# A change to a kernel

A Trainium2 kernel in raw Bass. Each change is traced through the code before it is run; then its result is given, and at the end why.

## The inputs

From the reference program:

~~~python
kernel_name = 'mk_decoder_postln_d1_seqx_r8_73bae4'
~~~

The reference program's inputs, by name, type and shape:

~~~text
x: float32 [8, 56, 128]
ctx_768: float32 [8, 1500, 96]
L0_attn_Wq: float32 [128, 128]
L0_attn_Wk: float32 [128, 128]
L0_attn_Wv: float32 [128, 128]
L0_attn_Wo: float32 [128, 128]
L0_attn_bo: float32 [128]
L0_attn_proj: float32 [16, 32, 8]
L0_xattn_Wq: float32 [128, 1024]
L0_xattn_Wk: float32 [96, 1024]
L0_xattn_Wv: float32 [96, 1024]
L0_xattn_Wo: float32 [1024, 128]
L0_xattn_bo: float32 [128]
L0_ffn_w_gate: int32 [384, 128]
L0_ffn_w_up: int32 [384, 128]
L0_ffn_w_down: int32 [128, 384]
~~~

## The kernel

This version passes the check below. Parts that the changes do not touch are left out, as marked.

~~~python
from contextlib import ExitStack
import concourse.bass as bass
from concourse import mybir
F32 = mybir.dt.float32
F32R = mybir.dt.float32r
I32 = mybir.dt.int32
ALU = mybir.AluOpType
ACT = mybir.ActivationFunctionType
AX = mybir.AxisListType
B, S, D = 8, 56, 128
SLOT = 64
PAIRS = B // 2
H = 16
DK = D // H
M = 32
G = 4
HG = H // G
KVW = HG * DK + HG
SELF_EPS = 1e-6
C, NCTX = 96, 1500
KT, KP = 12, 125
XD = 64
Q = H * S
QH = Q // 2
QT = Q // 128
KC = NCTX // 3
TU = 4
TW = NCTX // TU
HID = 384
HC = HID // 128
# ... lines 31 to 51 stand in the diff
PACKED = [(0, 0, 96, 0, 0), (1, 64, 32, 0, 96), (1, 0, 64, 1, 0), (2, 0, 64, 1, 64), (2, 64, 32, 2, 96), (3, 0, 96, 2, 0)]
MOVED = [move for move in PACKED if move[0] in (1, 2)]
PREP_SLOTS = 26
OUT_SLOTS = 6
def program(nc, x, ctx_in, sWq, sWk, sWv, sWo, sbo, proj, xWq, xWk, xWv, xWo, xbo, w_gate, w_up, w_down, out):
    with ExitStack() as stack:
        def sb(name, shape, dt=F32):
            return stack.enter_context(nc.sbuf_tensor(name, shape, dt))
        def ps(name, shape):
            return stack.enter_context(nc.psum_tensor(name, shape, F32))
        def sem(name):
            return stack.enter_context(nc.semaphore(name))
# ... lines 64 to 80 left out
        stats1 = sb("stats1", [128, PAIRS, 6])
        mv1 = sb("mv1", [128, PAIRS, 2])
        ve1 = sb("ve1", [128, PAIRS])
# ... lines 84 to 98 stand in the diff
        sums = sb("sums", [SUM_P, Q // SUM_P])
        rsums = sb("rsums", [SUM_P, Q // SUM_P])
        u_norm = sb("u_norm", [128, OUT_K, 2, SLOT])
# ... lines 102 to 112 left out
        kv = early("kv", [128, PAIRS, G, 2, KVW])
        phiqT = early("phiqT", [128, PAIRS, G, 128])
# ... lines 115 to 126 left out
        proj_wide, projT, kq_scaled, kq_sq = [
            features_only.enter_context(nc.sbuf_tensor(name, shape, F32)) for name, shape in
            (("proj_wide", [128, G, H, DK]), ("projT", [128, 512]), ("kq_scaled", [128, 2, 512]), ("kq_sq", [128, 2, 512]))]
        features_only.close()
# ... lines 131 to 139 stand in the diff
        p_lo = [sb(f"p_lo{i}", [KP, Q], F32R) for i in range(3)]
        u = sb("u", [C + 1, Q])
# ... lines 142 to 144 left out
        x2 = sb("x2", [128, D])
        x2T = sb("x2T", [128, 128])
# ... lines 147 to 152 stand in the diff
        mx = [mx_pair[:, i, :] for i in range(2)]
        banks = [sc[0][:, 0, :], sc[0][:, 1, :], sc[1][:, 0, :], sc[1][:, 1, :],
                 acc[:, 0, :], acc[:, 1, :], mx[0], mx[1]]
        bank_pairs = [sc[0], sc[1], acc, mx_pair]
        PR = range(PAIRS)
# ... lines 158 to 211 left out
        BANK_OF = {name: bank for name, bank, _, _ in FILLS}
        FREED_BY = {}
        for n, (name, bank, _, _) in enumerate(FILLS):
# ... lines 215 to 245 left out
        DVE_SETUP = [
# ... lines 247 to 255 left out
            ("qh", (0, 0)), ("ctx", 2), ("qh", (1, 1)), ("qh", (1, 0)), ("max", 0), ("max", 1), ("max", 2),
            ("max", 3), ("max", 4), ("max", 5), ("max", 6), ("max", 7), ("max", 10), ("max", 8), ("max", 9),
# ... lines 258 to 264 stand in the diff
        ORDER = {"act": ACT_SETUP, "dve": DVE_SETUP, "pool": POOL_SETUP, "pe": PE_SETUP}
        COUNT = {e: {n: i + 1 for i, n in enumerate(names)} for e, names in ORDER.items()}
        said = {e: 0 for e in ORDER}
        def done(engine, ins, name):
            assert ORDER[engine][said[engine]] == name, (engine, name, ORDER[engine][said[engine]])
            said[engine] += 1
            ins.then_inc(setup[engine], 1)
        def after(eng, engine, name):
            eng.wait_ge(setup[engine], COUNT[engine][name])
# ... lines 274 to 285 left out
        scores_ready = sem("scores_ready")
        phi_ready = sem("phi_ready")
        plo_ready = sem("plo_ready")
        pv_done = sem("pv_done")
        u_ready = sem("u_ready")
        mx_filled = sem("mx_filled")
        mx_freed = sem("mx_freed")
        cthi_ready = sem("cthi_ready")
        qhi_ready = sem("qhi_ready")
        qlo_ready = sem("qlo_ready")
        nathi_ready = sem("nathi_ready")
        nat_ready = sem("nat_ready")
# ... lines 298 to 303 stand in the diff
        rall_landed = sem("rall_landed")
        wvo_packed = sem("wvo_packed")
        moves_ready = sem("moves_ready")
        moved = sem("moved")
        unorm_ready = sem("unorm_ready")
# ... lines 309 to 316 left out
        last_scores = sem("last_scores")
        last_hi = sem("last_hi")
        last_lo = sem("last_lo")
        last_pv = sem("last_pv")
# ... lines 321 to 324 left out
        def slots(plan):
            n, number = 0, {}
# ... lines 327 to 339 left out
        def wait(eng, s, value):
            if isinstance(value, int) and value <= 0:
                return
            eng.wait_ge(s, value)
# ... lines 344 to 346 left out
        def _(sp):
            by_pairs = x.rearrange("(j p) i d -> p i j d", p=2)
            heads_of = proj.rearrange("(g l) m d -> l m g d", g=G)
            sp.dma_start(x_in[0:S, :, :], by_pairs[0]).then_inc(x_landed, 16)
            sp.dma_start(w_self[:, 1, :], sWk).then_inc(wkq_landed, 16)
# ... lines 352 to 355 left out
            sp.dma_start(w_self[:, 2, :], sWv).then_inc(wvo_landed, 16)
            sp.dma_start(w_self[:, 3, :], sWo).then_inc(wvo_landed, 16)
            sp.dma_start(wv_nat[:], xWv).then_inc(xv_landed, 16)
            sp.dma_start(wo_nat[:], xWo.rearrange("(n p) d -> p n d", p=128)).then_inc(xo_landed, 16)
            sp.dma_start(ctx_nat[:, 0], ctx_in[0].rearrange("(p t) c -> p t c", t=KT)).then_inc(ctx_landed[0], 16)
            after(sp, "dve", "x_zero")
            for par in range(2):
                sp.dma_start(x_sb[SLOT * par:SLOT * par + S, :, :], by_pairs[par]).then_inc(x_again, 16)
            for dst, bias in ((sbo_sb, sbo), (xbo_sb, xbo)):
                sp.dma_start(dst[:], bias.rearrange("(a d) -> a d", a=1).broadcast_to([128, D])).then_inc(bias_landed, 16)
            sp.dma_start(ctx_nat[:, 1], ctx_in[1].rearrange("(p t) c -> p t c", t=KT)).then_inc(ctx_landed[1], 16)
            sp.dma_start(ffn_int[:, 0], w_gate.rearrange("(c p) d -> p c d", p=128)).then_inc(ffn_landed, 16)
            sp.dma_start(ffn_int[:, 1], w_up.rearrange("(c p) d -> p c d", p=128)).then_inc(ffn_landed, 16)
            sp.dma_start(ffn_int[:, 2], w_down.rearrange("p (c h) -> p c h", c=HC)).then_inc(ffn_landed, 16)
# ... lines 370 to 372 left out
            for r, row, rows, c, at in PACKED:
                sp.dma_start(wvo[at:at + rows, c::3, :], wvo_heads[row:row + rows, r::4, :]).then_inc(wvo_packed, 16)
# ... lines 375 to 386 stand in the diff
                sp.dma_start(sums[:], u[C:C + 1, :].rearrange("a (p n) -> a p n", p=SUM_P)).then_inc(sums_landed, 16)
                sp.wait_ge(rsums_ready, b + 1)
                sp.dma_start(rsum_dram.ap().rearrange("a (p n) -> (a p) n", p=SUM_P), rsums[:]).then_inc(rrow_landed, 16)
                sp.wait_ge(rrow_landed, 16 * (b + 1))
                sp.dma_start(rsum_all[:], rsum_dram.ap().broadcast_to([C, Q])).then_inc(rall_landed, 16)
                sp.wait_ge(moves_ready, b + 1)
# ... lines 393 to 398 stand in the diff
                work(2 * k, 0, True)
                work(2 * k + 1, 1, True)
            work(B - 2, 0, False)
            pairs_out = out.rearrange("(j p) i d -> p i j d", p=2)
            sp.wait_ge(out_steps, out_step(PAIRS - 2, "x3"))
# ... lines 404 to 406 left out
            sp.wait_ge(out_steps, out_step(PAIRS - 1, "x3"))
            sp.dma_start(pairs_out[0, :, PAIRS - 1], x3[0:S, PAIRS - 1, :]).then_inc(stored, 16)
            sp.wait_ge(stored, 64)
        @block.gpsimd
        def _(pool):
            def prepare():
# ... lines 413 to 421 left out
                done("pool", pool.affine_select(out=half_norm[:], in_=half_norm[:], compare_op=ALU.is_ge, fill=0.0,
                                                base=DK - 1, pattern=[[DK, H]], channel_multiplier=-1), "norm2")
# ... lines 424 to 426 left out
            def masks():
                for hl in range(HG):
                    rows = slice(M * hl, M * hl + M)
# ... lines 430 to 438 left out
            def clear_sums():
                done("pool", pool.memset(u_norm[:], 0.0), "unorm_zero")
                pool.memset(cn_hi[0][:, :, C:C + 1].bitcast(F32), 1.0)
# ... lines 442 to 449 stand in the diff
            def bias_x():
                pool.wait_ge(bias_landed, 32)
# ... lines 452 to 461 left out
            def split_queries(b, par):
                pool.wait_ge(qhi_ready, b + 1)
                if isinstance(b, int) and b == 0:
                    for i in range(2):
                        for half in range(2):
                            after(pool, "act", ("q0", (i, half)))
# ... lines 468 to 474 stand in the diff
                pool.wait_ge(ctx_landed[par], 16 * landing(b, par))
                pool.wait_ge(nathi_ready, b + 1)
# ... lines 477 to 480 left out
                last.then_inc(nat_ready, 1)
            def normalize(b, par):
# ... lines 483 to 491 left out
                last.then_inc(unorm_ready, 1)
# ... lines 493 to 499 left out
            pool.sem_inc(unorm_ready, 1)
# ... lines 501 to 515 left out
            first_rstd(0)
            first_rstd(2)
# ... lines 518 to 530 stand in the diff
            with pool.Fori(0, 3) as k:
                landing_of[0] = k + 2
# ... lines 533 to 544 left out
        def _(act):
# ... lines 546 to 554 left out
            def evacuate(dst, name, src, step=None, scale=1.0):
                after(act, "pe", name)
                done("act", act.activation(dst, src, ACT.Copy, scale=scale), step or name)
            def bank(name):
                return banks[BANK_OF[name]]
# ... lines 560 to 567 left out
            def values_copy():
                after(act, "pool", ("ones", 1))
                for par in range(2):
                    rows = slice(SLOT * par, SLOT * par + S)
                    src = bank("v").rearrange("p (j g c) -> p j g c", j=PAIRS, g=G)[rows]
                    evacuate(v_masked[rows, :, par, :, 0:HG * DK], "v", src, "v" if par else "v0")
            def weight_copy(w, i):
                dst = {"k": wkT, "v": wvT}[w]
                src = bank(("wT", (w, i)))[:, 0:4 * C].rearrange("p (n c) -> p n c", n=4)
                evacuate(dst[:, 4 * i:4 * i + 4, :], ("wT", (w, i)), src)
            def vo_copy(i, par):
                dst = wvo_heads[:, 8 * i:8 * i + 8, :].rearrange("p (n two) d -> p two n d", two=2)[:, par]
                src = bank(("wvo", (i, par)))[0:C, :].rearrange("p (n d) -> p n d", n=4)
                evacuate(dst, ("wvo", (i, par)), src)
            def ffn_copy(i):
                src = bank(("ffnT", i))[:, 0:HID].rearrange("p (c n) -> p c n", c=HC)
# ... lines 584 to 590 left out
            def x1_copy(j):
                src = bank(("x1T", j))[:, 0:128].rearrange("p (b s) -> p b s", b=2)[:, :, 0:S]
# ... lines 593 to 597 left out
            def pair_queries_copy(i):
                src = bank(("qp", i))[:, 0:8 * S].rearrange("p (n q) -> p n q", n=4)
# ... lines 600 to 606 stand in the diff
                evacuate(qp[:, n, 2 * S:], ("qr", n), bank(("qr", n))[:, 0:(B - 2) * S], scale=float(XD) ** -0.5)
            def other_heads_copy(n, par):
# ... lines 609 to 615 stand in the diff
                               ACT.Copy).then_inc(cthi_ready, 1)
            def context_rows_hi(b, par, landed):
                act.wait_ge(ctx_landed[par], 16 * landed)
# ... lines 619 to 633 stand in the diff
                act.activation(tanh_g[:], mx[at % 2][:, 0:HID], ACT.Tanh, scale=0.5).then_inc(tanh_ready, 1)
            def last_tile(g, t):
                act.wait_ge(plo_ready, g - 1)
                act.wait_ge(pv_done, g - 2)
                for half in range(2):
                    cols = slice(QH * half, QH * half + QH)
                    act.wait_ge(last_scores, half + 1)
                    act.activation(p_full[t % 2][:, cols], sc[t % 2][0:KP, half, 0:QH], ACT.Exp)
                    act.activation(p_hi[t % 3][:, cols], sc[t % 2][0:KP, half, 0:QH], ACT.Exp).then_inc(last_hi, 1)
            def work(b, par, base, prep, pair, landed):
                plan = ring_plan(prep, pair is not None)
                number = slots(plan)
                for t in range(KT):
                    g = KT * b + t
                    if isinstance(b, int) and g == KT * B - 1:
# ... lines 649 to 663 stand in the diff
                    if t == 1 and not (isinstance(b, int) and b == 0):
                        collect(b - 1)
# ... lines 666 to 739 left out
            other_heads_copy(1, 1)
            for unit in range(TU):
# ... lines 742 to 748 stand in the diff
                          x3[SLOT:SLOT + S, PAIRS - 1, :]).then_inc(stored, 16)
        @block.vector
        def _(dve):
            def bank(name):
                return banks[BANK_OF[name]]
# ... lines 754 to 768 left out
            def scaled(n, name):
                after(dve, "pe", name)
                done("dve", dve.tensor_scalar(kq_scaled[:, n], bank(name), float(DK) ** -0.5, None, ALU.mult), name)
            def context_lo(b, par, slot, unit):
# ... lines 773 to 779 stand in the diff
                xw = bank(("xw", (n, j))).rearrange("p (h m) -> p h m", h=H)
                done("dve", dve.tensor_reduce(feat_max[:, n, j], xw, AX.X, ALU.max), ("fmax", (n, j)))
# ... lines 782 to 797 left out
            def mask_kv(j):
                after(dve, "pool", ("mask", HG - 1))
                after(dve, "pe", ("kv", j))
                src = bank(("kv", j))[:, 0:G * 2 * KVW].rearrange("p (n c) -> p n c", c=KVW)
# ... lines 802 to 828 left out
            def layer_norm(j):
                after(dve, "pool", ("rstd", j))
                done("dve", dve.tensor_scalar(x1[:, j], bank(("self", j))[:, 0:D], mv1[:, j, 0:1], rstd1[:, j:j + 1],
                                              ALU.subtract, ALU.mult), ("x1", j))
# ... lines 833 to 839 stand in the diff
                dst = q_hi[0][0:C, :].rearrange("c (n two s) -> c two n s", two=2, s=S)[:, par, 4 * i:4 * i + 4]
                src = bank(("q0", (i, par)))[0:C, 0:8 * S].rearrange("c (n b s) -> c n b s", n=4, b=2)
                done("dve", dve.tensor_copy(dst, src[:, :, 0]), ("qh", (i, par)))
            def first_queries_done():
# ... lines 844 to 846 left out
                dve.sem_inc(qhi_ready, 1)
            def first_chunk_max(n):
                after(dve, "pe", ("max", n))
                part = max_part[:].rearrange("p j c -> p (j c)")[:, 2 * n:min(2 * n + 2, len(MAXES))]
                src = bank_pairs[BANK_OF[("max", n)] // 2][:, :, 0:KC] if n < CHUNK_PAIRS else bank(("max", n))[:, 0:KC]
# ... lines 852 to 866 left out
            def chunk_max(slot, at, j, c):
                dve.wait_ge(mx_filled, slot + 1)
                dve.tensor_reduce(max_part[:, j, c:c + 1], mx[at % 2][:, 0:KC], AX.X, ALU.max).then_inc(mx_freed, 1)
# ... lines 870 to 894 left out
            def output(what, pair, slot, at):
                src = mx[at % 2]
                dve.wait_ge(mx_filled, slot + 1)
                last_pair = isinstance(pair, int) and pair == PAIRS - 1
                if what == "out" and last_pair:
                    dve.sem_inc(out_steps, 1)
                    layer_norm_stats(pair, src[:, 0:D], "")
                elif what == "out":
                    step(pair, dve.tensor_tensor(y2[:], src[:, 0:D], x1b[:, pair, :], ALU.add), "y2")
                    dve.sem_inc(mx_freed, 1)
                    layer_norm_stats(pair, y2[:], "")
                if what == "x2T":
                    step(pair, dve.tensor_copy(x2T[:], src[:, 0:128]), "x2T")
                    dve.sem_inc(mx_freed, 1)
                if what == "gate":
                    dve.wait_ge(tanh_ready, pair + 1)
                    step(pair, dve.scalar_tensor_tensor(out=silu_g[:], in0=tanh_g[:], scalar=1.0, in1=src[:, 0:HID],
                                                        op0=ALU.add, op1=ALU.mult), "silu")
                    dve.sem_inc(mx_freed, 1)
                if what == "up":
                    step(pair, dve.scalar_tensor_tensor(out=hidT[:].rearrange("p c s -> p (c s)"), in0=silu_g[:],
                                                        scalar=0.5, in1=src[:, 0:HID], op0=ALU.mult, op1=ALU.mult), "hid")
                    dve.sem_inc(mx_freed, 1)
                if what == "down" and last_pair:
                    dve.sem_inc(out_steps, 1)
                    layer_norm_stats(pair, src[:, 0:D], "3")
                elif what == "down":
                    step(pair, dve.tensor_tensor(y2[:], src[:, 0:D], x2[:], ALU.add), "y3")
                    dve.sem_inc(mx_freed, 2)
                    layer_norm_stats(pair, y2[:], "3")
            def finish_norm(pair, dst, n, name, src=y2[:], freed=0):
                dve.wait_ge(rstd_ready, 2 * pair + n)
                step(pair, dve.tensor_scalar(dst, src, mv2[:, 0:1], rstd2[:], ALU.subtract, ALU.mult), name)
                if freed:
# ... lines 929 to 935 stand in the diff
                if prep:
                    if isinstance(b, int):
# ... lines 938 to 945 stand in the diff
                        (kind, what), at = plan[(t, p)], number[(t, p)]
                        if kind == "transpose":
                            context_lo(b + 1, 1 - par, base + at, what)
                        elif kind == "max":
                            chunk_max(base + at, at, *what)
                            if what == MAXES[-1]:
                                join_maxima(b + 1, base + at + 1)
                        elif kind == "maxrow":
# ... lines 954 to 959 stand in the diff
                        finish_norm(pair, x2[:], 1, "x2")
                if pair is not None:
# ... lines 962 to 1069 left out
        def _(pe):
# ... lines 1071 to 1074 left out
            def mm(dst, lhsT, rhs, start=True, stop=True):
                return pe.matmul(dst, lhsT, rhs, start=start, stop=stop, skip_group_check=True)
# ... lines 1077 to 1104 left out
            def features_of(n, j, half):
                rows = slice(64 * half, 64 * half + 64)
                cols = slice(256 * half, 256 * half + 256)
# ... lines 1108 to 1120 left out
            def weight_transposes(w, i):
                pe.wait_ge({"k": xk_landed, "v": xv_landed}[w], 16)
                src = {"k": wk_nat, "v": wv_nat}[w]
                dst = fill(("wT", (w, i)))
                for n in range(4):
                    cols = slice(128 * (4 * i + n), 128 * (4 * i + n) + 128)
# ... lines 1127 to 1141 left out
            def ring(slot):
                wait(pe, mx_freed, slot - 1)
            def context_transposes(b, par, slot, unit, landed):
                ring(slot)
                pe.wait_ge(ctx_landed[par], 16 * landed)
                for n in range(KT // TU):
# ... lines 1148 to 1159 stand in the diff
                pe.transpose(mx[at % 2][0:QT, 0:128], max_neg[:], ident[:]).then_inc(mx_filled, 1)
# ... lines 1161 to 1173 stand in the diff
                mm(dst, cn_hi[par][:, t], p_hi[t % 3][:, cols], t == 0, False)
                mm(dst, cn_lo[par][:, t], p_hi[t % 3][:, cols], False, False)
                last = mm(dst, cn_hi[par][:, t], p_lo[t % 3][:, cols], False, t == KT - 1)
                if half:
                    last.then_inc(pv_done, 1)
            def output(what, pair, slot, at):
                ring(slot)
                dst = mx[at % 2]
                if what == "out":
                    last_pair = isinstance(pair, int) and pair == PAIRS - 1
                    pe.wait_ge(unorm_ready, 2 * pair + (2 if last_pair else 3))
                    if last_pair:
                        mm(dst[:, 0:D], ident[:], x1b[:, pair], True, False)
                        pe.wait_ge(moved, 16 * len(MOVED) * (B - 1))
                    if not last_pair:
                        pe.wait_ge(wvo_packed, 16 * len(PACKED))
                        pe.wait_ge(moved, 16 * len(MOVED) * (2 * pair + 2))
                    for n in range(OUT_K):
                        half, c, k = n // 6, n % 6 // 2, n % 2
                        at = 6 * half + 3 * k + c
                        if last_pair and k == 0:
                            pe.wait_ge(last_norm, 6 * half + 2 * c + 2)
                        last = mm(dst[:, 0:D], u_norm[:, at].rearrange("c p s -> c (p s)"), wvo[:, at],
                                  n == 0 and not last_pair, n == OUT_K - 1)
                if what == "x2T":
                    pe.wait_ge(out_steps, out_step(pair, "x2"))
                    last = pe.transpose(dst[:, 0:128], x2[:], ident[:])
                if what in ("gate", "up"):
                    pe.wait_ge(out_steps, out_step(pair, "x2T"))
                    for c in range(HC):
                        last = mm(dst[:, 128 * c:128 * c + 128], ffnT[:, 0 if what == "gate" else 1, c], x2T[:])
                if what == "down":
                    last_pair = isinstance(pair, int) and pair == PAIRS - 1
                    if last_pair:
                        mm(dst[:, 0:D], ident[:], x2[:], True, False)
                    pe.wait_ge(out_steps, out_step(pair, "hid"))
                    for c in range(HC):
                        last = mm(dst[:, 0:D], hidT[:, c], ffnT[:, 2, c], c == 0 and not last_pair, c == HC - 1)
                last.then_inc(mx_filled, 2 if what == "down" else 1)
# ... lines 1213 to 1259 stand in the diff
                for n in range(KT // TU):
                    last = pe.transpose(dst[0:C, KP * n:KP * n + KP], ctx_nat[:, 0, 3 * unit + n], ident[0:KP, 0:KP])
# ... lines 1262 to 1286 left out
            def numerators(j):
# ... lines 1288 to 1290 left out
                for g in range(G):
                    for par in range(2):
                        rows = slice(SLOT * par, SLOT * par + SLOT)
# ... lines 1294 to 1493 left out
def kernel(**inputs):
# ... lines 1495 to 1500 left out
    for name in _INS:
        a = _np.ascontiguousarray(inputs[name])
        arrays[f"in_{name}_dram"] = a
        args.append(nc.dram_tensor(f"in_{name}_dram", a.shape, _mybir.dt.from_np(a.dtype), kind="ExternalInput").ap())
    for i, (shape, dtype) in enumerate(_OUTS):
        dt = _mybir.dt.from_np(_np.dtype(dtype))
        args.append(nc.dram_tensor(f"out_{i}_dram", shape, dt, kind="ExternalOutput").ap())
# ... lines 1508 to 1511 left out
~~~

## The check

Each version is built for the chip and then run in the instruction-level simulator with its race detector on. The run must end, and the outputs must be finite and agree with the reference within bounds. A version can fail by a data race, a semaphore race, a deadlock, NaN or inf, wrong values, a read of memory that it has not written, or a refusal by the build. The simulator fills memory that was never written with NaN and refuses most reads of bytes that still belong to an earlier tile. The race detector takes semaphore waits and drains, with what follows from them, as order. Queue order serves between TensorE's matmuls and transposes, except in the row-tile case below; on another engine it does not order a compute instruction's write after an earlier compute instruction's read, whatever the distance. It also counts as data races, when nothing orders them, two engines on one PSUM bank and 32-partition quadrant, reads included; two matmuls from different row tiles of one tiling mode into one bank and quadrant; and two Pool instructions in which different Q7 cores both read or both write the same 16 partitions, the cores being counted from each operand's start partition. A wait on an engine's compute instruction covers its earlier compute instructions. Most reads of SBUF or PSUM bytes last written under another tensor's name are refused, padding included.

## Change 1, to the kernel above

~~~diff
--- before.py
+++ after.py
@@ -31,21 +31,24 @@
 LN_EPS = 1e-5
 SUM_P = 112
 MAXES = [(j, c) for c in range(3) for j in range(QT)]
+LOW, HIGH = slice(0, 64), slice(64, 128)
+FIRST, SECOND_SUMS, SECOND, FIRST_SUMS, PLACES = 10, 20, 30, 40, 50
+MAX_PLACES = ([(2, FIRST), (2, FIRST_SUMS)] + [(t, p) for t in range(3, 8) for p in (FIRST, SECOND_SUMS, FIRST_SUMS)]
+              + [(t, p) for t in (8, 9) for p in (SECOND_SUMS, FIRST_SUMS)])
 def ring_plan(prep, output):
     plan = {}
     if prep:
-        for u, at in enumerate([(0, 0), (0, 2), (1, 0), (1, 2)]):
+        for u, at in enumerate([(0, 0), (0, 1), (1, 0), (1, 1)]):
             plan[at] = ("transpose", u)
-        places = sorted([(t, p) for t in range(2, 10) for p in (1, 3)] + [(t, 2) for t in range(2, 7)])
-        for at, what in zip(places, MAXES):
+        for at, what in zip(MAX_PLACES, MAXES):
             plan[at] = ("max", what)
-        plan[(10, 3)] = ("maxrow", None)
+        plan[(10, SECOND - 1)] = ("maxrow", None)
     if output:
-        plan[(7, 2)] = ("out", None)
-        plan[(9, 2)] = ("x2T", None)
-        plan[(10, 0)] = ("gate", None)
-        plan[(10, 1)] = ("up", None)
-        plan[(11, 2)] = ("down", None)
+        plan[(8, 0)] = ("out", None)
+        plan[(9, SECOND - 1)] = ("x2T", None)
+        plan[(10, SECOND - 3)] = ("gate", None)
+        plan[(10, SECOND - 2)] = ("up", None)
+        plan[(11, SECOND - 1)] = ("down", None)
     return plan
 CHUNK_PAIRS = len(MAXES) // 2
 OUT_K = C * H // 128
@@ -84,15 +87,15 @@
         rstd1 = sb("rstd1", [128, PAIRS])
         x1 = sb("x1", [128, PAIRS, D])
         x1b = sb("x1b", [128, PAIRS, D])
-        q_all = sb("q_all", [C, B, Q])
-        wvo_heads = q_all[:].rearrange("c b q -> c (b q)")[:, 4 * Q:4 * Q + H * D].rearrange("c (h d) -> c h d", d=D)
+        q_all = sb("q_all", [C + 1, B, Q])
+        wvo_heads = q_all[0:C].rearrange("c b q -> c (b q)")[:, 4 * Q:4 * Q + H * D].rearrange("c (h d) -> c h d", d=D)
         ctx_nat = sb("ctx_nat", [KP, 2, KT, C])
         cn_hi = [sb("cn_hi0", [KP, KT, C + 1], F32R)]
         cn_lo = [sb("cn_lo0", [KP, KT, C + 1], F32R)]
-        ct_hi = [sb("ct_hi0", [C + 1, NCTX], F32R)]
-        ct_lo = [sb("ct_lo0", [C, NCTX], F32R)]
+        ct_hi = [sb("ct_hi0", [128, NCTX], F32R)]
+        ct_lo = [sb("ct_lo0", [C + 1, NCTX], F32R)]
         q_hi = [sb("q_hi0", [C + 1, Q], F32R)]
-        q_lo = [sb("q_lo0", [C, Q], F32R)]
+        q_lo = [sb("q_lo0", [128, Q], F32R)]
         max_part = sb("max_part", [128, QT, 3])
         max_neg = sb("max_neg", [128, QT])
         max_row = sb("max_row", [QT, 128], F32R)
@@ -131,9 +134,11 @@
         qp = early("qp", [128, 8, B * S])
         x1T = early("x1T", [128, B * S])
         setup_only.close()
+        k_low = [sb("k_low0", [128, NCTX], F32R)]
+        q_low = [sb("q_low0", [128, QH], F32R)]
         for pair_of, name, shape in (
-                (cn_hi, "cn_hi1", [KP, KT, C + 1]), (cn_lo, "cn_lo1", [KP, KT, C + 1]), (ct_hi, "ct_hi1", [C + 1, NCTX]),
-                (ct_lo, "ct_lo1", [C, NCTX]), (q_hi, "q_hi1", [C + 1, Q]), (q_lo, "q_lo1", [C, Q])):
+                (cn_hi, "cn_hi1", [KP, KT, C + 1]), (cn_lo, "cn_lo1", [KP, KT, C + 1]), (ct_hi, "ct_hi1", [128, NCTX]),
+                (ct_lo, "ct_lo1", [C + 1, NCTX]), (q_hi, "q_hi1", [C + 1, Q]), (q_lo, "q_lo1", [128, Q])):
             pair_of.append(sb(name, shape, F32R))
         p_full = [sb(f"p_full{i}", [KP, Q]) for i in range(2)]
         p_hi = [sb(f"p_hi{i}", [KP, Q], F32R) for i in range(3)]
@@ -147,6 +152,8 @@
         tanh_g = sb("tanh_g", [128, HID])
         silu_g = sb("silu_g", [128, HID])
         hidT = sb("hidT", [128, HC, 128])
+        k_low.append(sb("k_low1", [128, NCTX], F32R))
+        q_low.append(sb("q_low1", [128, QH], F32R))
         sc = [ps(f"sc{i}", [128, 2, 512]) for i in range(2)]
         acc = ps("acc", [128, 2, 512])
         mx_pair = ps("mx", [128, 2, 512])
@@ -258,7 +265,7 @@
             "maxrow", "x1b"]
         POOL_SETUP = [
             "ident0", "ident", "norm0", "norm1", "norm2", "mask0", "v_zero", "minus_half", ("mask", 0),
-            ("mask", 1), ("mask", 2), ("mask", 3), ("ones", 0), ("ones", 1), "ones0", "unorm_zero",
+            ("mask", 1), ("mask", 2), ("mask", 3), ("ones", 0), ("ones", 1), "ones0", "q_zero", "unorm_zero",
             "ones_nat0", ("eps", 0), "xbias", ("eps", 2), ("eps", 1), ("ffn", 0), ("eps", 3), ("ffn", 1),
             ("ffn", 2), ("rstd", 0), ("rstd", 2), ("rstd", 1), ("rstd", 3), "ones_nat1", "ones1"]
         setup = {"act": sem("act_setup"), "dve": sem("dve_setup"), "pool": sem("pool_setup"), "pe": sem("pe_setup")}
@@ -298,6 +305,12 @@
         maxneg_ready = sem("maxneg_ready")
         maxrow_ready = sem("maxrow_ready")
         maxrow_landed = sem("maxrow_landed")
+        queries_copied = sem("queries_copied")
+        keys_begun = sem("keys_begun")
+        keys_copied = sem("keys_copied")
+        scores_begun = sem("scores_begun")
+        sums_begun = sem("sums_begun")
+        max_begun = sem("max_begun")
         sums_landed = sem("sums_landed")
         rsums_ready = sem("rsums_ready")
         rrow_landed = sem("rrow_landed")
@@ -375,12 +388,27 @@
             def place_maxima(par):
                 sp.dma_start(q_hi[par][C:C + 1, :].rearrange("a (j q) -> a j q", j=QT).bitcast(F32),
                              max_row[:, :].bitcast(F32)).then_inc(maxrow_landed, 16)
+            def copy_queries(par):
+                sp.dma_start(q_lo[par][C:128, :].bitcast(F32), q_hi[par][64:C, :].bitcast(F32)).then_inc(queries_copied, 16)
+                sp.dma_start(q_low[par][HIGH, :].bitcast(F32), q_hi[par][LOW, QH:Q].bitcast(F32)).then_inc(queries_copied, 16)
+            def copy_keys(par, units, copied):
+                keys = slice(TW * units[0], TW * (units[1] + 1))
+                sp.dma_start(ct_hi[par][C:128, keys].bitcast(F32), ct_hi[par][64:C, keys].bitcast(F32)).then_inc(copied, 16)
+            def copy_low_keys(par):
+                sp.dma_start(k_low[par][HIGH, :].bitcast(F32), ct_hi[par][LOW, :].bitcast(F32)).then_inc(keys_copied, 16)
             def work(b, par, load):
+                sp.wait_ge(qhi_ready, b + 2)
+                copy_queries(1 - par)
                 if load:
                     wait(sp, cthi_ready, TU * (b + 1))
                     wait(sp, nat_ready, b + 1)
                     src = ctx_in[b + 2].rearrange("(p t) c -> p t c", t=KT)
                     sp.dma_start(ctx_nat[:, par], src).then_inc(ctx_landed[par], 16)
+                sp.wait_ge(cthi_ready, TU * (b + 1) + 2)
+                copy_keys(1 - par, (0, 1), keys_begun)
+                sp.wait_ge(cthi_ready, TU * (b + 2))
+                copy_keys(1 - par, (2, 3), keys_copied)
+                copy_low_keys(1 - par)
                 sp.wait_ge(maxrow_ready, b + 2)
                 place_maxima(1 - par)
                 sp.wait_ge(u_ready, 2 * b + 2)
@@ -393,6 +421,14 @@
                 for r, row, rows, c, at in MOVED:
                     sp.dma_start(u_norm[at:at + rows, c::3, par, 0:S],
                                  u[row:row + rows, :].rearrange("c (k r i) -> c r k i", r=4, i=S)[:, r]).then_inc(moved, 16)
+            after(sp, "pe", ("kv", PAIRS - 1))
+            for unit in range(TU):
+                after(sp, "act", ("cthi", unit))
+            copy_keys(0, (0, 1), keys_begun)
+            copy_keys(0, (2, 3), keys_copied)
+            copy_low_keys(0)
+            sp.wait_ge(qhi_ready, 1)
+            copy_queries(0)
             sp.wait_ge(maxrow_ready, 1)
             place_maxima(0)
             with sp.Fori(0, 3) as k:
@@ -442,8 +478,10 @@
                 done("pool", pool.memset(cn_lo[0][:, :, C:C + 1].bitcast(F32), 0.0), "ones_nat0")
             def key_ones():
                 after(pool, "pool", POOL_SETUP[POOL_SETUP.index("ones0") - 1])
-                done("pool", pool.memset(ct_hi[0][C:C + 1, :].bitcast(F32), 1.0), "ones0")
+                done("pool", pool.memset(ct_lo[0][C:C + 1, :].bitcast(F32), 1.0), "ones0")
                 after(pool, "pool", "ones0")
+                done("pool", pool.memset(q_all[C:C + 1, 1:B], 0.0), "q_zero")
+                after(pool, "pool", "q_zero")
             def keys_eps(j):
                 after(pool, "act", ("exp", (0, j)))
                 done("pool", pool.tensor_scalar(phi[:, 0, j], phi[:, 0, j], SELF_EPS, None, ALU.add), ("eps", j))
@@ -468,7 +506,7 @@
                 pool.sem_inc(pool_waited, 1)
                 for n in range(4):
                     cols = slice(Q // 4 * n, Q // 4 * (n + 1))
-                    last = pool.tensor_tensor(q_lo[par][:, cols], q_all[:, b, cols], q_hi[par][0:C, cols].bitcast(F32),
+                    last = pool.tensor_tensor(q_lo[par][0:C, cols], q_all[0:C, b, cols], q_hi[par][0:C, cols].bitcast(F32),
                                               ALU.subtract)
                 last.then_inc(qlo_ready, 1)
             def split_context(b, par):
@@ -518,13 +556,13 @@
             first_rstd(1)
             first_rstd(3)
             split_queries(0, 0)
-            after(pool, "pe", ("kv", PAIRS - 1))
-            after(pool, "pe", ("phiqT", PAIRS - 1))
+            for j in PR:
+                after(pool, "pe", ("num", j))
             pool.memset(cn_hi[1][:, :, C:C + 1].bitcast(F32), 1.0)
             done("pool", pool.memset(cn_lo[1][:, :, C:C + 1].bitcast(F32), 0.0), "ones_nat1")
             after(pool, "pool", "ones_nat1")
             pool.wait_ge(qlo_ready, 1)
-            done("pool", pool.memset(ct_hi[1][C:C + 1, :].bitcast(F32), 1.0), "ones1")
+            done("pool", pool.memset(ct_lo[1][C:C + 1, :].bitcast(F32), 1.0), "ones1")
             after(pool, "pool", "ones1")
             split_queries(1, 1)
             split_context(1, 1)
@@ -600,7 +638,7 @@
                 evacuate(qp[:, 4 * i:4 * i + 4, 0:2 * S], ("qp", i), src, scale=float(XD) ** -0.5)
             def pair_heads_copy(i, par):
                 after(act, "dve", ("qh", (i, par)))
-                dst = q_all[:, 0:2].rearrange("c b (n two s) -> c two n b s", two=2, s=S)[:, par, 4 * i:4 * i + 4]
+                dst = q_all[0:C, 0:2].rearrange("c b (n two s) -> c two n b s", two=2, s=S)[:, par, 4 * i:4 * i + 4]
                 src = bank(("q0", (i, par)))[0:C, 0:8 * S].rearrange("c (n b s) -> c n b s", n=4, b=2)
                 evacuate(dst, ("q0", (i, par)), src)
             def other_queries_copy(n):
@@ -609,7 +647,7 @@
                 act.wait_ge(wvo_packed, 16 * len(PACKED))
                 h = 2 * n + par
                 src = bank(("qs", (n, par)))[0:C, 0:(B - 2) * S].rearrange("c (b s) -> c b s", b=B - 2)
-                evacuate(q_all[:, 2:B, S * h:S * h + S], ("qs", (n, par)), src)
+                evacuate(q_all[0:C, 2:B, S * h:S * h + S], ("qs", (n, par)), src)
             def context_hi(b, par, slot, unit):
                 act.wait_ge(mx_filled, slot + 1)
                 act.activation(ct_hi[par][0:C, TW * unit:TW * unit + TW], mx[unit % 2][0:C, 0:TW],
@@ -619,15 +657,16 @@
                 wait(act, pv_done, KT * (b - 1))
                 act.activation(cn_hi[par][:, :, 0:C], ctx_nat[:, par], ACT.Copy).then_inc(nathi_ready, 1)
             def collect(b):
-                last = isinstance(b, int) and b == B - 1
-                if not last:
-                    act.wait_ge(pv_done, KT * (b + 1))
+                act.wait_ge(pv_done, KT * (b + 1))
                 act.wait_ge(unorm_ready, b + 1)
                 if not (isinstance(b, int) and b == 0):
                     act.wait_ge(moved, 16 * len(MOVED) * b)
+                act.activation(u[:, 0:QH], acc[0:C + 1, 0, 0:QH], ACT.Copy).then_inc(u_ready, 1)
+            def collect_last():
+                act.wait_ge(unorm_ready, B)
+                act.wait_ge(moved, 16 * len(MOVED) * (B - 1))
                 for half in range(2):
-                    if last:
-                        act.wait_ge(last_pv, half + 1)
+                    act.wait_ge(last_pv, half + 1)
                     act.activation(u[:, QH * half:QH * half + QH], acc[0:C + 1, half, 0:QH], ACT.Copy).then_inc(u_ready, 1)
             def tanh(pair, slot, at):
                 act.wait_ge(mx_filled, slot + 1)
@@ -649,15 +688,14 @@
                         last_tile(g, t)
                         continue
                     if (t, 0) in plan and plan[(t, 0)][0] == "transpose":
-                        context_hi(b + 1, 1 - par, base + number[(t, 0)], plan[(t, 0)][1])
-                    if (t, 0) in plan and plan[(t, 0)][0] == "gate":
-                        tanh(pair, base + number[(t, 0)], number[(t, 0)])
+                        for p in (0, 1):
+                            context_hi(b + 1, 1 - par, base + number[(t, p)], plan[(t, p)][1])
+                    if t == 10 and pair is not None:
+                        tanh(pair, base + number[(t, SECOND - 3)], number[(t, SECOND - 3)])
                     act.wait_ge(scores_ready, g + 1)
                     wait(act, plo_ready, g - 1)
                     act.activation(p_full[t % 2][:].rearrange("k (s q) -> k s q", s=2), sc[t % 2][0:KP, :, 0:QH],
                                    ACT.Exp)
-                    if (t, 2) in plan and plan[(t, 2)][0] == "transpose":
-                        context_hi(b + 1, 1 - par, base + number[(t, 2)], plan[(t, 2)][1])
                     wait(act, pv_done, g - 2)
                     act.activation(p_hi[t % 3][:].rearrange("k (s q) -> k s q", s=2), sc[t % 2][0:KP, :, 0:QH],
                                    ACT.Exp).then_inc(phi_ready, 1)
@@ -742,7 +780,7 @@
                 after(act, "act", ("cthi", unit))
             act.sem_inc(cthi_ready, TU)
             sequence_loop(act, work)
-            collect(B - 1)
+            collect_last()
             tanh(PAIRS - 1, LAST_BASE + FINAL.index("gate"), FINAL.index("gate"))
             act.wait_ge(out_steps, out_step(PAIRS - 1, "x3"))
             act.dma_start(out.rearrange("(j p) i d -> p i j d", p=2)[1, :, PAIRS - 1],
@@ -773,7 +811,7 @@
                 dve.wait_ge(mx_filled, slot + 1)
                 dve.wait_ge(cthi_ready, TU * b + unit + 1)
                 cols = slice(TW * unit, TW * unit + TW)
-                dve.tensor_tensor(ct_lo[par][:, cols], mx[unit % 2][0:C, 0:TW], ct_hi[par][0:C, cols].bitcast(F32),
+                dve.tensor_tensor(ct_lo[par][0:C, cols], mx[unit % 2][0:C, 0:TW], ct_hi[par][0:C, cols].bitcast(F32),
                                   ALU.subtract).then_inc(mx_freed, 1)
             def feature_max(n, j):
                 after(dve, "pe", ("xw", (n, j)))
@@ -833,7 +871,7 @@
             def first_context_lo(unit):
                 after(dve, "act", ("cthi", unit))
                 cols = slice(TW * unit, TW * unit + TW)
-                done("dve", dve.tensor_tensor(ct_lo[0][:, cols], bank(("ctx", unit))[0:C, 0:TW],
+                done("dve", dve.tensor_tensor(ct_lo[0][0:C, cols], bank(("ctx", unit))[0:C, 0:TW],
                                               ct_hi[0][0:C, cols].bitcast(F32), ALU.subtract), ("ctx", unit))
             def first_queries_hi(i, par):
                 after(dve, "pe", ("q0", (i, par)))
@@ -929,7 +967,14 @@
                     dve.sem_inc(mx_freed, freed)
             def queries_hi(b, par):
                 wait(dve, scores_ready, KT * (b - 1))
-                dve.tensor_copy(q_hi[par][0:C, :], q_all[:, b, :]).then_inc(qhi_ready, 1)
+                after(dve, "pool", "q_zero")
+                dve.tensor_copy(q_hi[par][:], q_all[:, b, :]).then_inc(qhi_ready, 1)
+            def collect(b):
+                dve.wait_ge(pv_done, KT * (b + 1))
+                dve.wait_ge(unorm_ready, b + 1)
+                if not (isinstance(b, int) and b == 0):
+                    dve.wait_ge(moved, 16 * len(MOVED) * b)
+                dve.tensor_copy(u[:, QH:Q], acc[0:C + 1, 1, 0:QH]).then_inc(u_ready, 1)
             def work(b, par, base, prep, pair, landed):
                 plan = ring_plan(prep, pair is not None)
                 number = slots(plan)
@@ -938,8 +983,9 @@
                         after(dve, "act", ACT_SETUP[-1])
                     queries_hi(b + 1, 1 - par)
                 for t in range(KT):
-                    for p in range(4):
-                        if p == 2 and not (isinstance(b, int) and b == 0 and t == 0):
+                    exp_place = 0 if t < 2 else SECOND_SUMS
+                    for p in range(PLACES):
+                        if p == exp_place and not (isinstance(b, int) and b == 0 and t == 0):
                             exp_lo(KT * b + t - 1, (t - 1) % KT)
                         if (t, p) not in plan:
                             continue
@@ -954,6 +1000,8 @@
                             copy_maxima(b + 1, base + at, at)
                         else:
                             output(kind, pair, base + at, at)
+                    if t == 1 and not (isinstance(b, int) and b == 0):
+                        collect(b - 1)
                     if t == 3 and not (isinstance(b, int) and b == 0):
                         reciprocals(b - 1)
                     if t == 8 and pair is not None:
@@ -1148,12 +1196,20 @@
                     last = pe.transpose(mx[unit % 2][0:C, KP * n:KP * n + KP], ctx_nat[:, par, 3 * unit + n],
                                         ident[0:KP, 0:KP])
                 last.then_inc(mx_filled, 1)
-            def max_scores(b, par, slot, at, j, c):
+            def max_low(b, par, slot, at, j, c):
                 ring(slot)
                 pe.wait_ge(qhi_ready, b + 1)
-                pe.wait_ge(cthi_ready, TU * (b + 1))
-                mm(mx[at % 2][:, 0:KC], q_hi[par][0:C, 128 * j:128 * j + 128],
-                   ct_hi[par][0:C, KC * c:KC * c + KC]).then_inc(mx_filled, 1)
+                pe.wait_ge(cthi_ready, TU * b + (2 if c == 0 else TU))
+                mm(mx[at % 2][:, 0:KC], q_hi[par][LOW, 128 * j:128 * j + 128], ct_hi[par][LOW, KC * c:KC * c + KC],
+                   True, False).then_inc(max_begun, 1)
+            def max_high(b, par, at, j, c):
+                pe.wait_ge(max_begun, len(MAXES) * (b - 1) + MAXES.index((j, c)) + 1)
+                pe.wait_ge(keys_begun, 16 * (b + 1))
+                if c:
+                    pe.wait_ge(keys_copied, 32 * (b + 1))
+                rows = slice(64, C + 1)
+                mm(mx[at % 2][:, 0:KC], q_hi[par][rows, 128 * j:128 * j + 128], ct_hi[par][rows, KC * c:KC * c + KC],
+                   False, True).then_inc(mx_filled, 1)
             def turn_maxima(b, slot, at):
                 ring(slot)
                 pe.wait_ge(maxneg_ready, b + 1)
@@ -1161,13 +1217,30 @@
             def scores(g, t, par, half):
                 dst = sc[t % 2][0:KP, half, 0:QH]
                 cols, keys = slice(QH * half, QH * half + QH), slice(KP * t, KP * t + KP)
-                mm(dst, ct_hi[par][:, keys], q_hi[par][:, cols], True, False)
-                mm(dst, ct_lo[par][:, keys], q_hi[par][0:C, cols], False, False)
-                last = mm(dst, ct_hi[par][0:C, keys], q_lo[par][:, cols], False, True)
-                if isinstance(g, int) and g == KT * B - 1:
-                    last.then_inc(last_scores, 1)
-                elif half:
-                    last.then_inc(scores_ready, 1)
+                mm(dst, ct_hi[par][0:C, keys], q_hi[par][0:C, cols], True, False)
+                mm(dst, ct_lo[par][:, keys], q_hi[par][:, cols], False, False)
+                mm(dst, ct_hi[par][0:C, keys], q_lo[par][0:C, cols], False, True).then_inc(last_scores, 1)
+            def scores_low(t, par, half, n):
+                dst = sc[t % 2][0:KP, half, 0:QH]
+                cols, keys = slice(QH * half, QH * half + QH), slice(KP * t, KP * t + KP)
+                k, q = ((ct_hi, q_hi), (ct_lo, q_hi), (ct_hi, q_lo))[n]
+                return mm(dst, k[par][LOW, keys], q[par][LOW, cols], half == 0 and n == 0, half == 1 and n == 2)
+            def scores_high(t, par, half, n):
+                dst = sc[t % 2][0:KP, half, 0:QH]
+                cols, keys = slice(QH * half, QH * half + QH), slice(KP * t, KP * t + KP)
+                rows = slice(64, C + 1)
+                if n == 0:
+                    return mm(dst, ct_hi[par][HIGH, keys], q_lo[par][HIGH, cols], half == 1, False)
+                if n == 1:
+                    return mm(dst, k_low[par][HIGH, keys], q_low[par][HIGH, :], False, False)
+                return mm(dst, ct_lo[par][rows, keys], q_hi[par][rows, cols], False, half == 0)
+            def part_sum(t, par, half, high, n):
+                dst, cols = acc[0:C + 1, half, 0:QH], slice(QH * half, QH * half + QH)
+                rows = slice(64, KP) if high else LOW
+                c, p = ((cn_hi, p_hi), (cn_lo, p_hi), (cn_hi, p_lo))[n]
+                first = half == high
+                return mm(dst, c[par][rows, t], p[t % 3][rows, cols], t == 0 and n == 0 and first,
+                          t == KT - 1 and n == 2 and not first)
             def context_sum(t, par, half):
                 dst = acc[0:C + 1, half, 0:QH]
                 cols = slice(QH * half, QH * half + QH)
@@ -1213,47 +1286,104 @@
             def sum_step(b, t, par, part):
                 if part == 0:
                     pe.wait_ge(plo_ready, KT * b + t + 1)
-                    if t == 0:
-                        pe.wait_ge(nat_ready, b + 1)
-                if t == 0:
-                    wait(pe, u_ready, 2 * b - 1 + part if not (isinstance(b, int) and b == 0) else 0)
                 context_sum(t, par, part)
             def work(b, par, base, prep, pair, landed):
                 plan = ring_plan(prep, pair is not None)
                 number = slots(plan)
-                def extra(t, p):
-                    if (t, p) not in plan:
-                        return
-                    (kind, what), at = plan[(t, p)], number[(t, p)]
-                    if kind == "transpose":
-                        context_transposes(b + 1, 1 - par, base + at, what, landed)
-                    elif kind == "max":
-                        max_scores(b + 1, 1 - par, base + at, at, *what)
-                    elif kind == "maxrow":
-                        turn_maxima(b + 1, base + at, at)
-                    else:
-                        output(kind, pair, base + at, at)
-                first = isinstance(b, int) and b == 0
-                for t in range(KT):
-                    extra(t, 0)
-                    g = KT * b + t
+                def others(t, begin, end):
+                    for p in range(begin, end):
+                        if (t, p) not in plan:
+                            continue
+                        (kind, what), at = plan[(t, p)], number[(t, p)]
+                        if kind == "transpose":
+                            context_transposes(b + 1, 1 - par, base + at, what, landed)
+                        elif kind == "maxrow":
+                            turn_maxima(b + 1, base + at, at)
+                        else:
+                            output(kind, pair, base + at, at)
+                def begin_max(t, p):
+                    if (t, p) in plan:
+                        at = number[(t, p)]
+                        max_low(b + 1, 1 - par, base + at, at, *plan[(t, p)][1])
+                def end_max(t, p):
+                    if (t, p) in plan:
+                        max_high(b + 1, 1 - par, number[(t, p)], *plan[(t, p)][1])
+                def first_scores(t):
+                    begin_max(t, FIRST)
+                    scores_high(t, par, 1, 0)
+                    scores_low(t, par, 0, 0)
+                    scores_high(t, par, 1, 1)
+                    scores_low(t, par, 0, 1)
+                    end_max(t, FIRST)
+                    scores_low(t, par, 0, 2)
                     if t == 0:
                         pe.wait_ge(maxrow_landed, 16 * (b + 1))
+                    scores_high(t, par, 1, 2).then_inc(scores_begun, 1)
+                def second_scores(t):
+                    pe.wait_ge(scores_begun, KT * b + t + 1)
+                    scores_high(t, par, 0, 0)
+                    scores_low(t, par, 1, 1)
+                    scores_high(t, par, 0, 2)
+                    scores_low(t, par, 1, 2).then_inc(scores_ready, 1)
+                def first_sums(t, of, of_par, at):
+                    pe.wait_ge(plo_ready, KT * b + t - 1)
+                    if of == 0:
+                        pe.wait_ge(nat_ready, b + 1)
+                        wait(pe, u_ready, 2 * b)
+                    begin_max(t, at)
+                    wait(pe, pv_done, KT * b + t - 2)
+                    part_sum(of, of_par, 1, True, 0)
+                    part_sum(of, of_par, 0, False, 0)
+                    part_sum(of, of_par, 1, True, 1)
+                    part_sum(of, of_par, 0, False, 1)
+                    end_max(t, at)
+                    part_sum(of, of_par, 0, False, 2)
+                    part_sum(of, of_par, 1, True, 2).then_inc(sums_begun, 1)
+                def second_sums(t, of, of_par, at):
+                    begin_max(t, at)
+                    pe.wait_ge(sums_begun, KT * b + t - 2 if of != KT - 1 else KT * b)
+                    part_sum(of, of_par, 0, True, 0)
+                    part_sum(of, of_par, 1, False, 0)
+                    part_sum(of, of_par, 0, True, 1)
+                    part_sum(of, of_par, 1, False, 1)
+                    end_max(t, at)
+                    part_sum(of, of_par, 1, False, 2)
+                    part_sum(of, of_par, 0, True, 2).then_inc(pv_done, 1)
+                first = isinstance(b, int) and b == 0
+                final = isinstance(b, int) and b == B - 1
+                for t in range(KT):
+                    g = KT * b + t
+                    others(t, 0, FIRST)
+                    if t == 0:
                         pe.wait_ge(qlo_ready, b + 1)
+                        pe.wait_ge(queries_copied, 32 * (b + 1))
+                        pe.wait_ge(keys_begun, 16 * (b + 1))
+                        pe.wait_ge(keys_copied, 32 * (b + 1))
                     wait(pe, phi_ready, g - 1)
-                    scores(g, t, par, 0)
-                    extra(t, 1)
-                    scores(g, t, par, 1)
-                    extra(t, 2)
-                    if t >= 2:
+                    if final and t == KT - 1:
+                        scores(g, t, par, 0)
+                        scores(g, t, par, 1)
                         sum_step(b, t - 2, par, 0)
+                        sum_step(b, t - 2, par, 1)
+                        continue
+                    first_scores(t)
+                    others(t, FIRST + 1, SECOND_SUMS)
+                    if t >= 3:
+                        second_sums(t, t - 3, par, SECOND_SUMS)
+                    elif t < 2 and not first:
+                        second_sums(t, KT + t - 3, 1 - par, SECOND_SUMS)
+                    others(t, SECOND_SUMS + 1, SECOND)
+                    second_scores(t)
+                    others(t, SECOND + 1, FIRST_SUMS)
+                    if final and t == KT - 2:
+                        sum_step(b, t - 2, par, 0)
+                        sum_step(b, t - 2, par, 1)
+                    elif t >= 2:
+                        first_sums(t, t - 2, par, FIRST_SUMS)
                     elif not first:
-                        sum_step(b - 1, KT + t - 2, 1 - par, 0)
-                    extra(t, 3)
-                    if t >= 2:
-                        sum_step(b, t - 2, par, 1)
-                    elif not first:
-                        sum_step(b - 1, KT + t - 2, 1 - par, 1)
+                        first_sums(t, KT + t - 2, 1 - par, FIRST_SUMS)
+                    if t == 1 and not first:
+                        second_sums(t, KT - 1, 1 - par, FIRST_SUMS + 1)
             def transposed_context(unit):
                 pe.wait_ge(ctx_landed[0], 16)
                 dst = fill(("ctx", unit))
~~~

### Trace

1. Hunks in order.
 - `ring_plan`: new places 10/20/40; the output steps move.
 - `q_all`, `ct_lo` get 97 rows; `ct_hi`, `q_lo` 128 rows.
 - New `k_low`, `q_low`, slot 0 after `setup_only.close()`, slot 1 after `hidT`.
 - POOL_SETUP gains "q_zero".
 - Six new semaphores.
 - SP: `copy_queries`, `copy_keys`, `copy_low_keys` in the prologue and in `work`.
 - Pool: the ones row moves to `ct_lo`; `q_all` row 96 is zeroed; `ones1` and its neighbours wait on "num".
 - ACT: `collect` takes only bank 0 of `acc`; `collect_last` is new; `tanh` and `context_hi` move.
 - DVE: `queries_hi` copies 97 rows; `collect` takes `acc` bank 1; `exp_lo` moves.
 - PE: `max_low`/`max_high`, scores and sums by 64-row tiles.

2. Plan count. MAXES has 7*3 = 21 entries. MAX_PLACES has 2 + 5*3 + 2*2 = 21. With 4 transposes and 1 maxrow that is 26 = PREP_SLOTS. The output kinds are still five, with `down` counting 2, so 6. The ring stays at 32 slots and parity holds.

3. Arithmetic of the split scores. `scores_high` n=0 contracts rows 64..127: rows 64..95 give key-hi times query-lo, and rows 96..127 hold copies of `ct_hi[64:C]` and `q_hi[64:C]`, so they give hi times hi. n=1 uses `k_low` and `q_low` for the low hi times hi of half 1, and `scores_low` accordingly omits n=0 there. n=2 over rows 64..96 adds key-lo times query-hi and the ones row times the maximum. Each product appears once per half.

4. Start flags. Half 1 starts at `scores_high(…,1,0)`, half 0 at `scores_low(…,0,0)`, in two banks. For `acc`, `first = half == high` starts both banks in `first_sums(of=0)`, and `second_sums` never starts. The starts are single and come first.

5. Are writes by different row tiles to one bank ordered? `second_scores` waits `scores_begun >= KT*b+t+1`, raised by the last matmul of `first_scores`, which covers earlier ones. `second_sums` for t=3 waits `sums_begun` KT*b+1, the count after tile 0. For t=0 it waits KT*b-2, the count after tile 9 of the previous sequence. `first_sums` waits `pv_done` KT*b+t-2, which is tile t-3 finished. `max_high` waits `max_begun`. PSUM ordering across row tiles is closed; the Trainium skill's PSUM page names exactly this collision for different row tiles.

6. Who writes row 96 of `q_hi` before `max_high` reads it? `queries_hi` copies all 97 rows after "q_zero", giving 0 there, and `ct_hi` row 96 is a finite copy. `place_maxima` comes only after `maxrow_ready`, behind all the maxima. The first sequence's maxima are in setup and do not use `max_high`. The read is covered.

7. Can `queries_copied` be met by a mixture of two sequences' DMAs? SP leaves `work(b)` only after `u_ready >= 2b+2`. That needs `pv_done` KT*(b+1), issued by PE at t=1 of `work(b+1)`, behind its t=0 wait of 32*(b+2). The earlier copies have therefore landed before the next are issued.

8. Where does SP issue the key copies relative to its other waits? In `work(b)` the order is: `qhi_ready`, `copy_queries`, optional load, `cthi_ready >= TU*(b+1)+2`, `copy_keys(1 - par, (0, 1), keys_begun)`, the remaining keys, `maxrow_ready >= b+2`, `place_maxima`, `u_ready >= 2*b+2`, sums DMA, `rsums_ready >= b+1`, further DMAs, `moves_ready >= b+1`. Then `work(b+1)` starts. Waits on this queue block everything after them.

9. First trip, b=0. The prologue raises `keys_begun` to 16. SP `work(0)` waits `cthi_ready` 6, met at t=0 by ACT's two `context_hi`, and raises `keys_begun` to 32. PE at t=2 calls `max_high(1, …)`, which waits 16*(1+1) = 32. It passes. Maxima and maxrow finish, SP places them, then waits `u_ready >= 2`.

10. b=1. `u_ready` 2 comes from ACT `collect(0)` and DVE `collect(0)`, both at t=1 of `work(1)`. PE supplies `pv_done` 12 at the end of its t=1, from `second_sums(t, KT - 1, …, FIRST_SUMS + 1)`. DVE's `exp_lo(11)` at t=0 place 0 permits it. Thus `u_ready` reaches 2 and SP sends `sums`. SP then waits `rsums_ready >= 1`.

11. When is `rsums_ready` raised to 1? By `reciprocals(b-1)`, called in DVE `work(1)` at `if t == 3`, after that trip's place loop. Its body is left out, but its only loop call is there, and DVE gets to it after t=2 and t=3 places.

12. DVE at t=2 of `work(1)` meets place (2, FIRST), a "max". `chunk_max` does `dve.wait_ge(mx_filled, slot + 1)`. The four transposes have raised `mx_filled` only to base+4, while this slot is base+4 and needs base+5. `max_low` increments only `max_begun`; `mx_filled` comes from `max_high`.

13. PE at t=2 of `work(1)` calls `max_high(2, …)`: `pe.wait_ge(keys_begun, 16 * (b + 1))` with b=2 is 48. The value stands at 32. The next 16 come from SP `work(1)`'s `copy_keys`, which stands behind SP `work(0)`'s `rsums_ready >= 1`.

14. Does anything break that ring? Could the copy for sequence 2 be issued by another queue? `copy_keys` is called only in the SP block. Could DVE skip the max at t=2? `work(1)` prepares sequence 2, so the plan holds it. Before the change PE's `max_scores` waited only `mx_freed` (through `ring(slot)`), `qhi_ready` and `cthi_ready`, none from SP, so DVE reached t=3 freely. The cycle is now: PE waits SP, SP waits DVE's reciprocals, DVE waits PE.

15. Remaining places. `tanh` at t=10 sits before exp(10); PE issues gate before `second_scores(10)`, and DVE's x2T at t=9 precedes it, so no hang there. Setup overlays under `k_low0` depend on lines left out.

16. Weighing: the arithmetic and PSUM order look right, and a possible overlay race is unproven. The cycle of steps 10 to 14 follows from counts alone on every schedule and appears in the second sequence. The forecast is that the run stops with PE at `keys_begun` 48, SP at `rsums_ready` 1 and DVE at `mx_filled`.

Verdict before the run: it deadlocks (chance of passing: 4 in 100).

### Result

The version failed with a semaphore race.

~~~text
SemaphoreRace: SP (I-104) increments semaphore 132:queries_copied from 32 to 48 and is not ordered after PE (I-2546)'s wait for it >= 32, which can be met by SP (I-90) (incremented it to 16), SP (I-91) (incremented it to 32) and also by SP (I-91) (incremented it to 32) and this update: on hardware the wait may pass after either.
~~~

## Trying a fix

PE's wait for `queries_copied` >= 32 in `work(0)` counts the prologue's `copy_queries(0)`: I-90 raises it to 16, I-91 to 32. SP's `work(0)` waits only `qhi_ready` >= 2, then issues the next `copy_queries`, whose first DMA, I-104, raises 32 to 48. SP never waits for its own earlier copies, so I-104 follows neither PE's wait nor both counted increments. Step 7 orders later sequences, not this pair. The new copy calls caused it; `keys_begun` and `keys_copied` share the slip. Each issuer must first wait for the previous full count. Those waits leave the hidden cycle of steps 10 to 14: SP issues the next keys behind `rsums_ready`. ACT produces these keys, so it can issue their copies without that dependency.

~~~diff
--- before.py
+++ after.py
@@ -399,4 +399,5 @@
             def work(b, par, load):
                 sp.wait_ge(qhi_ready, b + 2)
+                sp.wait_ge(queries_copied, 32 * (b + 1))
                 copy_queries(1 - par)
                 if load:
@@ -405,9 +406,4 @@
                     src = ctx_in[b + 2].rearrange("(p t) c -> p t c", t=KT)
                     sp.dma_start(ctx_nat[:, par], src).then_inc(ctx_landed[par], 16)
-                sp.wait_ge(cthi_ready, TU * (b + 1) + 2)
-                copy_keys(1 - par, (0, 1), keys_begun)
-                sp.wait_ge(cthi_ready, TU * (b + 2))
-                copy_keys(1 - par, (2, 3), keys_copied)
-                copy_low_keys(1 - par)
                 sp.wait_ge(maxrow_ready, b + 2)
                 place_maxima(1 - par)
@@ -653,4 +649,12 @@
                 act.activation(ct_hi[par][0:C, TW * unit:TW * unit + TW], mx[unit % 2][0:C, 0:TW],
                                ACT.Copy).then_inc(cthi_ready, 1)
+            def copy_keys(b, par, half):
+                copied = keys_copied if half else keys_begun
+                act.wait_ge(cthi_ready, TU * b + 2 * half + 2)
+                act.wait_ge(copied, (32 if half else 16) * b)
+                keys = slice(2 * TW * half, 2 * TW * (half + 1))
+                act.dma_start(ct_hi[par][C:128, keys].bitcast(F32), ct_hi[par][64:C, keys].bitcast(F32)).then_inc(copied, 16)
+                if half:
+                    act.dma_start(k_low[par][HIGH, :].bitcast(F32), ct_hi[par][LOW, :].bitcast(F32)).then_inc(copied, 16)
             def context_rows_hi(b, par, landed):
                 act.wait_ge(ctx_landed[par], 16 * landed)
@@ -691,4 +695,5 @@
                         for p in (0, 1):
                             context_hi(b + 1, 1 - par, base + number[(t, p)], plan[(t, p)][1])
+                        copy_keys(b + 1, 1 - par, t)
                     if t == 10 and pair is not None:
                         tanh(pair, base + number[(t, SECOND - 3)], number[(t, SECOND - 3)])
~~~

Every new query or key increment now follows the full count of the copies before it. ACT issues the key DMAs at t=0 and t=1, after its own conversions, so PE's wait for `keys_begun` 48 no longer depends on `rsums_ready`. The transposes' `mx_filled` waits place earlier key reads before the overwrite. Counts and space stay unchanged. The main risk is a fault hidden by the early stop, likely an overlay under `k_low0` or an ordering in left-out lines; passing is somewhat more likely than not. Chance of passing: 60 in 100.

The patched version passed the check.

The run confirms the patched version, which was not run on a chip. The patch cures the fault. No run tested the `keys_begun` wait or the move to ACT alone. ACT gives up some freedom: it now issues key copies and waits for earlier ones.

- "`keys_copied` share the slip": false. `cthi_ready` 8 needs PE's t=1 transposes, after its t=0 wait, so that wait is extra order.
- "must first wait": order after PE's wait also serves.
- "Every": a pair's second DMA does not wait for its first.

## Why change 1 failed

For a wait for at least a count, an uncounted increment is safe when it is ordered after the wait, or after the increments that the wait counted. The Trainium skill's DMA page gives the reason: a DMA's 16 increments come from engines that finish separately, so a later DMA's early increments can complete the count while an earlier copy is unfinished. PE could then read unfinished rows of `q_lo[0]` or `q_low[0]`. A chip is exposed too.

Before the change these lines were protected by the absence of such copies: apart from row `C` of `q_hi`, which SP's `place_maxima` fills under `maxrow_landed`, scores read only rows that DVE, ACT and Pool had written.

`keys_begun` had the same gap, since `cthi_ready` 6 needs only PE's t=0 transposes, issued before PE's wait for 16. No run reported it.

The trace in hindsight. Step 7 asked the right question but tested only the boundary between `work(b)` and `work(b+1)`, where `u_ready` does order the copies. Between prologue and `work(0)` stand only `maxrow_ready` 1 and `qhi_ready` 2, while PE's wait for 32 comes after `others(t, 0, FIRST)` at t=0. Those printed lines show the race. Step 9 walked past the same gap for `keys_begun`, taking 16 then 32 as harmless.

The cycle of steps 10 to 14 recounts correctly. No run reached it, because the race comes in the first sequence. The patched version lacks it: ACT issues the key copies at t=0 and t=1 of `work(1)`, with no wait on SP's `rsums_ready`. Step 16 ranked that later hang first.

To carry over. When DMAs for successive buffers share one counting semaphore, test the step from prologue to first loop trip separately: the next DMA's issue must be ordered after the consumer's wait on the previous total or after the increments that this wait counts, or each buffer needs its own semaphore.
